# Idle-filling TensorE matmuls into spare PSUM columns at kernel start and around the last two CROSS2 groups

A Trainium2 kernel in raw Bass, reviewed for correctness before it was run.

## The reference

~~~python
import numpy as np
import jax
import jax.numpy as jnp
def _softmax(x, axis=-1):
    return jax.nn.softmax(x, axis=axis)
def _gelu(x):
    return jax.nn.gelu(x, approximate=True)
def _silu(x):
    return jax.nn.silu(x)
def _sigmoid(x):
    return jax.nn.sigmoid(x)
def _layernorm(x, axis=-1, eps=1e-05):
    m = jnp.mean(x, axis=axis, keepdims=True)
    v = jnp.var(x, axis=axis, keepdims=True)
    return (x - m) / jnp.sqrt(v + eps)
def _scatter_add(tgt, idx, src, axis=0):
    return tgt.at[idx].add(src)
def _segment_sum(src, seg, n):
    return jax.ops.segment_sum(src, seg, n)
kernel_name = 'mk_xattn_seq_d2_seqx_r8_9d7c83'
def setup_inputs(seed: int=0):
    np.random.seed(seed)
    _w = jnp.asarray
    def _rec_inputs():
        import jax
        import jax.numpy as jnp
        _rk = jax.random.key(seed)
        x = 7.22e-05 + 1 * jax.random.normal(jax.random.fold_in(_rk, 1), (32, 64, 128), jnp.float32)
        _lenS = 64 - jax.random.randint(jax.random.fold_in(_rk, 7), (32,), 0, max(1, 64 // 4) + 1, jnp.int32)
        _lenS2 = 64 - jax.random.randint(jax.random.fold_in(_rk, 8), (32,), 0, max(1, 64 // 4) + 1, jnp.int32)
        _ctx_768P = jax.random.normal(jax.random.fold_in(_rk, 11), (32, 16, 96), jnp.float32)
        _ctx_768c = jax.random.dirichlet(jax.random.fold_in(_rk, 511), 0.3 * jnp.ones((16,), jnp.float32), (32, 64))
        _ctx_768t = jnp.einsum('bsk,bkd->bsd', _ctx_768c, _ctx_768P)
        _ctx_768t = _ctx_768t * jax.lax.rsqrt(jnp.mean(jnp.square(_ctx_768t)) + 1e-12) * 0.953939
        ctx_768 = 0.000651243 + 0.998673 * (_ctx_768t + 0.3 * jax.random.normal(jax.random.fold_in(_rk, 611), (32, 64, 96), jnp.float32))
        return (x, ctx_768)
    x, ctx_768 = _rec_inputs()
    def _L0_xattn_setup():
        import jax, jax.numpy as jnp
        import numpy as np
        HEADS = 16
        D_HEAD = 64
        EPS = 1e-05
        def _ln(x, g, b):
            m = jnp.mean(x, axis=-1, keepdims=True)
            v = jnp.var(x, axis=-1, keepdims=True)
            return (x - m) * jax.lax.rsqrt(v + EPS) * g + b
        def _attn(xq, xc, Wq, Wk, Wv, Wo, bo):
            B, N, _ = xq.shape
            S = xc.shape[1]
            q = (xq @ Wq).reshape(B, N, HEADS, D_HEAD)
            k = (xc @ Wk).reshape(B, S, HEADS, D_HEAD)
            v = (xc @ Wv).reshape(B, S, HEADS, D_HEAD)
            scale = D_HEAD ** (-0.5)
            scores = jnp.einsum('bnhd,bshd->bhns', q, k) * scale
            attn = jax.nn.softmax(scores, axis=-1)
            out = jnp.einsum('bhns,bshd->bnhd', attn, v).reshape(B, N, HEADS * D_HEAD)
            return out @ Wo + bo
        def _geglu_ff(x, Wp, bp, Wf, bf):
            h = x @ Wp + bp
            a, gate = jnp.split(h, 2, axis=-1)
            return a * jax.nn.gelu(gate, approximate=False) @ Wf + bf
        key = jax.random.key(seed)
        ks = jax.random.split(key, 16)
        dim, ctx, inner, ffin = (128, 96, HEADS * D_HEAD, 4 * 128)
        def w(k, i, o):
            return jax.random.normal(k, (i, o), jnp.float32) * i ** (-0.5)
        inp = {'x': jax.random.normal(ks[0], (4, 256, dim), jnp.float32), 'context': jax.random.normal(ks[1], (4, 77, ctx), jnp.float32), 'Wq1': w(ks[2], dim, inner), 'Wk1': w(ks[3], dim, inner), 'Wv1': w(ks[4], dim, inner), 'Wo1': w(ks[5], inner, dim), 'bo1': jnp.zeros((dim,), jnp.float32), 'Wq2': w(ks[6], dim, inner), 'Wk2': w(ks[7], ctx, inner), 'Wv2': w(ks[8], ctx, inner), 'Wo2': w(ks[9], inner, dim), 'bo2': jnp.zeros((dim,), jnp.float32), 'Wp': w(ks[10], dim, 2 * ffin), 'bp': jnp.zeros((2 * ffin,), jnp.float32), 'Wf': w(ks[11], ffin, dim), 'bf': jnp.zeros((dim,), jnp.float32), 'g1': jnp.ones((dim,), jnp.float32), 'b1': jnp.zeros((dim,), jnp.float32), 'g2': jnp.ones((dim,), jnp.float32), 'b2': jnp.zeros((dim,), jnp.float32), 'g3': jnp.ones((dim,), jnp.float32), 'b3': jnp.zeros((dim,), jnp.float32)}
        return inp
    _L0_xattn_all = _L0_xattn_setup()
    _L0_xattn_in = {k: v for k, v in _L0_xattn_all.items() if k in ('Wq1', 'Wk1', 'Wv1', 'Wo1', 'bo1', 'Wq2', 'Wk2', 'Wv2', 'Wo2', 'bo2', 'Wp', 'bp', 'Wf', 'bf', 'g1', 'b1', 'g2', 'b2', 'g3', 'b3')}
    del _L0_xattn_all
    def _L1_xattn_setup():
        import jax, jax.numpy as jnp
        import numpy as np
        LATENT = 128
        TEXT = 96
        HEADS = 16
        HEAD_DIM = LATENT // HEADS
        SCALE = HEAD_DIM ** (-0.5)
        LN_EPS = 1e-05
        key = jax.random.key(seed)
        ks = jax.random.split(key, 16)
        B, Tx, Txf = (4, 512, 32)
        def lin(k, fan_in, fan_out):
            bound = 1.0 / np.sqrt(fan_in)
            kw, kb = jax.random.split(k)
            W = jax.random.uniform(kw, (fan_in, fan_out), jnp.float32, -bound, bound)
            b = jax.random.uniform(kb, (fan_out,), jnp.float32, -bound, bound)
            return (W, b)
        Wq, bq = lin(ks[0], LATENT, LATENT)
        Wk, bk = lin(ks[1], TEXT, LATENT)
        Wv, bv = lin(ks[2], TEXT, LATENT)
        Wo, bo = lin(ks[3], LATENT, LATENT)
        W1, b1 = lin(ks[4], LATENT, 4 * LATENT)
        W2, b2 = lin(ks[5], 4 * LATENT, LATENT)
        return {'x': jax.random.normal(ks[6], (B, Tx, LATENT), jnp.float32), 'xf': jax.random.normal(ks[7], (B, Txf, TEXT), jnp.float32), 'Wq': Wq, 'bq': bq, 'Wk': Wk, 'bk': bk, 'Wv': Wv, 'bv': bv, 'Wo': Wo, 'bo': bo, 'ln_g': jnp.ones((LATENT,), jnp.float32), 'ln_b': jnp.zeros((LATENT,), jnp.float32), 'W1': W1, 'b1': b1, 'W2': W2, 'b2': b2}
    _L1_xattn_all = _L1_xattn_setup()
    _L1_xattn_in = {k: v for k, v in _L1_xattn_all.items() if k in ('Wq', 'bq', 'Wk', 'bk', 'Wv', 'bv', 'Wo', 'bo', 'ln_g', 'ln_b', 'W1', 'b1', 'W2', 'b2')}
    del _L1_xattn_all
    return {'x': x, 'ctx_768': ctx_768, 'L0_xattn_Wq1': _L0_xattn_in['Wq1'], 'L0_xattn_Wk1': _L0_xattn_in['Wk1'], 'L0_xattn_Wv1': _L0_xattn_in['Wv1'], 'L0_xattn_Wo1': _L0_xattn_in['Wo1'], 'L0_xattn_bo1': _L0_xattn_in['bo1'], 'L0_xattn_Wq2': _L0_xattn_in['Wq2'], 'L0_xattn_Wk2': _L0_xattn_in['Wk2'], 'L0_xattn_Wv2': _L0_xattn_in['Wv2'], 'L0_xattn_Wo2': _L0_xattn_in['Wo2'], 'L0_xattn_bo2': _L0_xattn_in['bo2'], 'L0_xattn_Wp': _L0_xattn_in['Wp'], 'L0_xattn_bp': _L0_xattn_in['bp'], 'L0_xattn_Wf': _L0_xattn_in['Wf'], 'L0_xattn_bf': _L0_xattn_in['bf'], 'L0_xattn_g1': _L0_xattn_in['g1'], 'L0_xattn_b1': _L0_xattn_in['b1'], 'L0_xattn_g2': _L0_xattn_in['g2'], 'L0_xattn_b2': _L0_xattn_in['b2'], 'L0_xattn_g3': _L0_xattn_in['g3'], 'L0_xattn_b3': _L0_xattn_in['b3'], 'L1_xattn_Wq': _L1_xattn_in['Wq'], 'L1_xattn_bq': _L1_xattn_in['bq'], 'L1_xattn_Wk': _L1_xattn_in['Wk'], 'L1_xattn_bk': _L1_xattn_in['bk'], 'L1_xattn_Wv': _L1_xattn_in['Wv'], 'L1_xattn_bv': _L1_xattn_in['bv'], 'L1_xattn_Wo': _L1_xattn_in['Wo'], 'L1_xattn_bo': _L1_xattn_in['bo'], 'L1_xattn_ln_g': _L1_xattn_in['ln_g'], 'L1_xattn_ln_b': _L1_xattn_in['ln_b'], 'L1_xattn_W1': _L1_xattn_in['W1'], 'L1_xattn_b1': _L1_xattn_in['b1'], 'L1_xattn_W2': _L1_xattn_in['W2'], 'L1_xattn_b2': _L1_xattn_in['b2']}
def reference(x, ctx_768, L0_xattn_Wq1, L0_xattn_Wk1, L0_xattn_Wv1, L0_xattn_Wo1, L0_xattn_bo1, L0_xattn_Wq2, L0_xattn_Wk2, L0_xattn_Wv2, L0_xattn_Wo2, L0_xattn_bo2, L0_xattn_Wp, L0_xattn_bp, L0_xattn_Wf, L0_xattn_bf, L0_xattn_g1, L0_xattn_b1, L0_xattn_g2, L0_xattn_b2, L0_xattn_g3, L0_xattn_b3, L1_xattn_Wq, L1_xattn_bq, L1_xattn_Wk, L1_xattn_bk, L1_xattn_Wv, L1_xattn_bv, L1_xattn_Wo, L1_xattn_bo, L1_xattn_ln_g, L1_xattn_ln_b, L1_xattn_W1, L1_xattn_b1, L1_xattn_W2, L1_xattn_b2):
    import jax
    import jax.numpy as jnp
    def _L0_xattn_ref(x, context, Wq1, Wk1, Wv1, Wo1, bo1, Wq2, Wk2, Wv2, Wo2, bo2, Wp, bp, Wf, bf, g1, b1, g2, b2, g3, b3):
        import jax, jax.numpy as jnp
        import numpy as np
        HEADS = 16
        D_HEAD = 64
        EPS = 1e-05
        def _ln(x, g, b):
            m = jnp.mean(x, axis=-1, keepdims=True)
            v = jnp.var(x, axis=-1, keepdims=True)
            return (x - m) * jax.lax.rsqrt(v + EPS) * g + b
        def _attn(xq, xc, Wq, Wk, Wv, Wo, bo):
            B, N, _ = xq.shape
            S = xc.shape[1]
            q = (xq @ Wq).reshape(B, N, HEADS, D_HEAD)
            k = (xc @ Wk).reshape(B, S, HEADS, D_HEAD)
            v = (xc @ Wv).reshape(B, S, HEADS, D_HEAD)
            scale = D_HEAD ** (-0.5)
            scores = jnp.einsum('bnhd,bshd->bhns', q, k) * scale
            attn = jax.nn.softmax(scores, axis=-1)
            out = jnp.einsum('bhns,bshd->bnhd', attn, v).reshape(B, N, HEADS * D_HEAD)
            return out @ Wo + bo
        def _geglu_ff(x, Wp, bp, Wf, bf):
            h = x @ Wp + bp
            a, gate = jnp.split(h, 2, axis=-1)
            return a * jax.nn.gelu(gate, approximate=False) @ Wf + bf
        x = _attn(_ln(x, g1, b1), _ln(x, g1, b1), Wq1, Wk1, Wv1, Wo1, bo1) + x
        x = _attn(_ln(x, g2, b2), context, Wq2, Wk2, Wv2, Wo2, bo2) + x
        x = _geglu_ff(_ln(x, g3, b3), Wp, bp, Wf, bf) + x
        return x
    def _L1_xattn_ref(x, xf, Wq, bq, Wk, bk, Wv, bv, Wo, bo, ln_g, ln_b, W1, b1, W2, b2):
        import jax, jax.numpy as jnp
        import numpy as np
        LATENT = 128
        TEXT = 96
        HEADS = 16
        HEAD_DIM = LATENT // HEADS
        SCALE = HEAD_DIM ** (-0.5)
        LN_EPS = 1e-05
        B, Tx, D = x.shape
        Txf = xf.shape[1]
        q = (x @ Wq + bq).reshape(B, Tx, HEADS, HEAD_DIM).transpose(0, 2, 1, 3)
        k = (xf @ Wk + bk).reshape(B, Txf, HEADS, HEAD_DIM).transpose(0, 2, 1, 3)
        v = (xf @ Wv + bv).reshape(B, Txf, HEADS, HEAD_DIM).transpose(0, 2, 1, 3)
        scores = jnp.einsum('bhqd,bhkd->bhqk', q * SCALE, k)
        probs = jax.nn.softmax(scores, axis=-1)
        attn = jnp.einsum('bhqk,bhkd->bhqd', probs, v)
        out = attn.transpose(0, 2, 1, 3).reshape(B, Tx, D)
        out = out @ Wo + bo
        mu = jnp.mean(out, axis=-1, keepdims=True)
        var = jnp.var(out, axis=-1, keepdims=True)
        h = (out - mu) * jax.lax.rsqrt(var + LN_EPS) * ln_g + ln_b
        h = jax.nn.gelu(h @ W1 + b1, approximate=False)
        ffn = h @ W2 + b2
        out = out + ffn
        return x + out
    x = _L0_xattn_ref(x, ctx_768, L0_xattn_Wq1, L0_xattn_Wk1, L0_xattn_Wv1, L0_xattn_Wo1, L0_xattn_bo1, L0_xattn_Wq2, L0_xattn_Wk2, L0_xattn_Wv2, L0_xattn_Wo2, L0_xattn_bo2, L0_xattn_Wp, L0_xattn_bp, L0_xattn_Wf, L0_xattn_bf, L0_xattn_g1, L0_xattn_b1, L0_xattn_g2, L0_xattn_b2, L0_xattn_g3, L0_xattn_b3)
    x = _L1_xattn_ref(x, ctx_768, L1_xattn_Wq, L1_xattn_bq, L1_xattn_Wk, L1_xattn_bk, L1_xattn_Wv, L1_xattn_bv, L1_xattn_Wo, L1_xattn_bo, L1_xattn_ln_g, L1_xattn_ln_b, L1_xattn_W1, L1_xattn_b1, L1_xattn_W2, L1_xattn_b2)
    return x
_drawn_inputs = setup_inputs
def setup_inputs(seed=0):
    import zlib
    import numpy as np
    out = dict(_drawn_inputs(seed))
    spreads = {'L0_xattn_bo1': (0.0, 0.1),
     'L0_xattn_bo2': (0.0, 0.1),
     'L0_xattn_bp': (0.0, 0.1),
     'L0_xattn_bf': (0.0, 0.1),
     'L0_xattn_g1': (1.0, 0.2),
     'L0_xattn_b1': (0.0, 0.1),
     'L0_xattn_g2': (1.0, 0.2),
     'L0_xattn_b2': (0.0, 0.364),
     'L0_xattn_g3': (1.0, 0.2),
     'L0_xattn_b3': (0.0, 0.1),
     'L1_xattn_ln_g': (1.0, 0.2),
     'L1_xattn_ln_b': (0.0, 0.5)}
    factors = {'L1_xattn_bq': 26.188, 'L1_xattn_bk': 64.0, 'L1_xattn_b1': 4.459, 'L1_xattn_b2': 3.097}
    for name, (base, spread) in spreads.items():
        noise = np.random.default_rng([zlib.crc32(name.encode()), seed]).standard_normal(out[name].shape)
        drawn = base * np.exp(spread * noise) if base else spread * noise
        out[name] = jnp.asarray(drawn.astype(out[name].dtype))
    for name, factor in factors.items():
        out[name] = (out[name] * factor).astype(out[name].dtype)
    return out
~~~

## The kernel before

This version passed the check below.

Parts that the change does not touch are left out, as marked.

~~~python
import concourse.bass as bass
from concourse import mybir
from contextlib import ExitStack
F32 = mybir.dt.float32
F32R = mybir.dt.float32r
ACT = mybir.ActivationFunctionType
ALU = mybir.AluOpType
AX = mybir.AxisListType
B, N, D, C = 32, 64, 128, 96
H, DH = 16, 64
H1 = D // H
FF = 4 * D
EPS = 1e-5
ROWS = 128
TILES = B * N // ROWS
T = 2
GB = T * ROWS // N
GR = T * ROWS
GROUPS = TILES // T
PAIRS = H // 2
BANK = 512
SELF, CROSS, GEGLU, CROSS2, FFN = range(5)
PHASES = 5
WARM_UP = 8
WITH_CTX = (CROSS, CROSS2)
PROJ_BY_DVE = (5, 7)
def copiers(kind, i):
    if kind == "proj":
        return (0, 1) if i in PROJ_BY_DVE else (1, 0)
    if kind == "val":
        return 1, 1
    if kind == "av":
        return (1, 0) if i % 2 == 0 else (0, 1)
    if kind in ("x", "qk", "at", "up1", "pt"):
        return 1, 0
    return 0, 1
class Step:
    def __init__(self, phase, first, turn=None, turns=1):
        self.phase, self.first, self.turn, self.turns = phase, first, turn, turns
        self.parity = first % 2
    def ahead(self, k):
        if self.first + k < GROUPS:
            return Step(self.phase, self.first + k, self.turn, self.turns)
        assert self.turn is None
        return Step(self.phase + 1, self.first + k - GROUPS) if self.phase + 1 < PHASES else None
    def before(self):
        if self.first > 0:
            return Step(self.phase, self.first - 1, self.turn, self.turns)
        return Step(SELF, GROUPS - 1) if self.phase == CROSS else None
    def is_group(self, phase, first):
        return self.turn is None and self.phase == phase and self.first == first
    def at(self, scale, offset=0):
        if self.turn is None:
            return self.first * scale + offset
        return self.turn * (2 * scale) + (self.first * scale + offset)
class Counts:
    def __init__(self):
        self.total, self.value, self.uses, self.start = {}, {}, [], {}
        self.x(SELF, 0)
        self.p(SELF, 0, range(4))
        self.x(SELF, 1)
        self.p(SELF, 0, range(4, 8))
        for p in range(PHASES):
            for g in range(GROUPS):
                self.group(p, g)
    def tick(self, name, key, n=1):
        self.total[name] = self.total.get(name, 0) + n
        self.value[(name, *key)] = self.total[name]
    def use(self, kind, p, g, i=0, staged=True):
        self.tick("full", (kind, p, g, i))
        for name, n in zip(("act", "dve"), copiers("up1" if kind == "up" and p == FFN else kind, i)):
            self.tick(name, (kind, p, g, i), n)
        if staged:
            self.uses.append((kind, p, g, i))
    def x(self, p, g):
        if p != CROSS2:
            for name in ("stats", "mean", "rstd", "biased"):
                self.tick(name, (p, g))
            if p in (SELF, CROSS) or (p == GEGLU and g < 2):
                self.tick("centred", (p, g))
            if p == FFN:
                self.tick("summed2", (p, g))
        self.tick("normed", (p, g))
        if p != CROSS2:
            self.tick("high", (p, g))
            self.tick("rest", (p, g))
        if p in WITH_CTX:
            self.tick(f"ctx{g % 2}", (p, g), 16)
            self.tick("ctx_turned", (p, g))
        self.use("x", p, g)
    def p(self, p, g, which=None):
        if p == CROSS2:
            self.qk(p, g)
            self.use("v", p, g)
# ... lines 95 to 188 left out
def attention_blocks(nc, w, out):
    cnt = Counts()
    ctx = ExitStack()
    with ctx:
        def sb(name, shape, dt=F32):
            return ctx.enter_context(nc.sbuf_tensor(name, shape, dt))
        def ps(name, shape):
            return ctx.enter_context(nc.psum_tensor(name, shape, F32))
        def sem(name):
            return ctx.enter_context(nc.semaphore(name))
        rows = sb("rows", [ROWS, TILES * D])
        rows2 = sb("rows2", [ROWS, TILES * D])
        ident = sb("ident", [128, 128])
        headmask = sb("headmask", [128, H])
        eightmask = sb("eightmask", [128, H // 2])
# ... lines 204 to 252 left out
        BIAS = 100
        FIRST_VECTORS = {G1: "L0_xattn_g1", B1_: "L0_xattn_b1", BIAS + BO1: "L0_xattn_bo1"}
        VECTORS = {G2: "L0_xattn_g2", B2_: "L0_xattn_b2", G3: "L0_xattn_g3", B3_: "L0_xattn_b3", G4: "L1_xattn_ln_g",
                   B4_: "L1_xattn_ln_b", BQ: "L1_xattn_bq", BK: "L1_xattn_bk", BP: "L0_xattn_bp", BF1: "L1_xattn_b1",
                   BIAS + BO2: "L0_xattn_bo2", BIAS + BFF: "L0_xattn_bf", BIAS + BO3: "L1_xattn_bo",
                   BIAS + BV: "L1_xattn_bv", BIAS + BLAST: "L1_xattn_b2"}
        scp = ps("scp", [128, 4, BANK])
        stage = [ps(f"stage{n}", [128, BANK]) for n in range(3)]
        out0p = ps("out0p", [128, BANK])
        full = sem("stage_full")
        act = sem("stage_copied_act")
# ... lines 264 to 314 left out
        def each_group(eng, body, looks_far=False):
            for p in range(PHASES):
                if p in (SELF, CROSS):
                    for g in range(GROUPS):
                        body(Step(p, g))
                    continue
                lead, tail = (2 if p == CROSS2 else 0), (4 if looks_far and p in (GEGLU, FFN) else 2)
                for g in range(lead):
                    body(Step(p, g))
# ... lines 324 to 329 left out
        def own_bank(kind, step):
            return kind == "down" or (kind == "up" and step.first >= 1) or \
                (kind == "x" and (step.first < 2 if step.phase == CROSS2 else step.first >= 2 and step.phase in (GEGLU, FFN)))
        def home(kind, step, i=0):
            if kind == "av" and i < 2:
# ... lines 335 to 341 left out
            end = (cnt.start[("uses", step.phase, 0)] - 1) % 3
            return (stage[(end + 1) % 3], stage[(end + 2) % 3], out0p, stage[end])[i]
        def far(s):
            starts = s.turn is None and s.first == GROUPS - 1 and s.phase in (CROSS, CROSS2)
            three = s.ahead(3) if starts or s.phase in (GEGLU, FFN) else None
            return three if three and three.phase in (GEGLU, FFN) else None
        def masked_keys(s):
            return masked_k[:, s.parity, :, :].rearrange("p (b h) n -> p b h n", b=GB)
# ... lines 350 to 373 left out
        def _(sp):
# ... lines 375 to 382 left out
                    dst, s = raw[p][key], w[f"L0_xattn_W{key}{p + 1}"]
                sp.dma_start(dst, s).then_inc(loaded_w[p][key], 16)
            load_rows(0, T, loaded_rows[0])
            load_weight(SELF, "q")
            load_weight(SELF, "k")
            load_rows(T, T, loaded_rows[1])
            load_weight(SELF, "v")
            load_rows(2 * T, TILES - 2 * T, loaded_rows[2])
            load_weight(SELF, "o")
            for key in "qkvo":
                load_weight(CROSS, key)
            for dst, name in VECTORS.items():
                load_vector(sp, dst, name, loaded_small)
            for dst, s in ((wp[:, :], w["L0_xattn_Wp"]), (w1[:, :], w["L1_xattn_W1"]),
                           (wf[:, :, :], w["L0_xattn_Wf"].rearrange("(a p) d -> p a d", p=128)),
                           (w2[:, :, :], w["L1_xattn_W2"].rearrange("(a p) d -> p a d", p=128)),
                           (wq1[:, :], w["L1_xattn_Wq"]), (wk1[:, :], w["L1_xattn_Wk"]),
                           (wv1[:, :], w["L1_xattn_Wv"]), (wo1[:, :], w["L1_xattn_Wo"])):
                sp.dma_start(dst, s).then_inc(loaded_ffn, 16)
            c = w["ctx_768"].rearrange("b n d -> (b n) d").rearrange("(t p) d -> p t d", p=ROWS)
            def load_ctx(step):
                sp.dma_start(ctx_in[step.parity][:, :, :],
                             c[:, bass.ds(step.at(T), T), :]).then_inc(ctx_loaded[step.parity], 16)
            for p in WITH_CTX:
                for g in range(2):
                    if p == CROSS2:
                        sp.wait_ge(ctx_turned, cnt.at("ctx_turned", Step(CROSS, GROUPS - 2 + g)))
                    load_ctx(Step(p, g))
                with sp.Fori(0, GROUPS // 2 - 1) as turn:
                    for g in range(2):
                        sp.wait_ge(ctx_turned, cnt.at("ctx_turned", Step(p, g, turn, GROUPS // 2 - 1)))
                        load_ctx(Step(p, g + 2, turn, GROUPS // 2 - 1))
            o = out.rearrange("b n d -> (b n) d").rearrange("(t p) d -> p t d", p=ROWS)
            def store(step):
                sp.wait_ge(dve, cnt.at("dve", step, kind="down"))
                sp.dma_start(o[:, bass.ds(step.at(T), T), :],
                             row_slice(rows2, step, 0, T).rearrange("p (t d) -> p t d", d=D)).then_inc(stored, 16)
            with sp.Fori(0, GROUPS // 2 - 1) as turn:
                store(Step(FFN, 0, turn, GROUPS // 2 - 1))
                store(Step(FFN, 1, turn, GROUPS // 2 - 1))
            store(Step(FFN, GROUPS - 2))
            store(Step(FFN, GROUPS - 1))
            sp.wait_ge(stored, 16 * GROUPS)
        @block.tensor
        def _(pe):
            def stage_for(group, kind, step, i=0):
                n = cnt.uses.index((kind, step.phase, step.first, i))
                bank = home(kind, step, i)
                if own_bank(kind, step):
                    if kind == "up" and i == 3:
                        pe.wait_ge(dve, cnt.start_of("dve", group))
                    return bank
                if kind == "up" and i == 2 and step.is_group(GEGLU, 1):
                    pe.wait_ge(added, cnt.at("added", Step(CROSS, GROUPS - 1)))
                if group is not None and (group.phase in (GEGLU, FFN) or group.is_group(CROSS2, 0)):
                    into = n - cnt.start[("uses", group.phase, group.first)]
                    if into == 2 and cnt.uses[n - 3][0] != "down":
                        pe.wait_ge(dve, cnt.start_of("dve", group))
                    if into < 3:
                        return bank
                elif group is None and n < 3:
                    return bank
                kind, p, g, i = cnt.uses[n - 3]
                turn, turns = (group.turn, group.turns) if group is not None else (None, 1)
                a, v = copiers("up1" if kind == "up" and p == FFN else kind, i)
                if a:
                    pe.wait_ge(act, cnt.at("act", Step(p, g, turn, turns), i, kind=kind))
                if v:
                    pe.wait_ge(dve, cnt.at("dve", Step(p, g, turn, turns), i, kind=kind))
                return bank
            def three(dst, weights, moving, start=True):
                (wh, wr), (mh, mr) = weights, moving
                nc.tensor.matmul(dst, wh, mh, start=start, stop=False)
                nc.tensor.matmul(dst, wh, mr, start=False, stop=False)
                return nc.tensor.matmul(dst, wr, mh, start=False, stop=True)
            def x_step(s, group):
                bank = stage_for(group, "x", s)
                pe.wait_ge(normed, cnt.at("normed", s))
                if s.phase in WITH_CTX:
                    pe.wait_ge(ctx_loaded[s.parity], cnt.at(f"ctx{s.parity}", s))
                    for t in range(T):
                        last = nc.tensor.transpose(bank[0:C, GR + t * ROWS:GR + (t + 1) * ROWS],
                                                   ctx_in[s.parity][:, t, :], ident[:, :])
                    last.then_inc(ctx_turned, 1)
                for t in range(T):
                    last = nc.tensor.transpose(bank[:, t * ROWS:(t + 1) * ROWS], xn[:, t, :], ident[:, :])
                last.then_inc(full, 1)
            def proj_step(s, group, which=range(8)):
                if which[0] == 0:
                    pe.wait_ge(rest, cnt.at("rest", s))
                for i in which:
                    if s.is_group(SELF, 0) and i % 2 == 0:
                        pe.wait_ge(rest_self, 1 + i // 2)
                    if s.is_group(CROSS, 0) and i % 4 == 0:
                        pe.wait_ge(rest_cross, 1 + i // 4)
                    weights, moving, k = ((wq_s, src[s.parity], D), (wk_s, keys_of(s), kdim[s.phase]))[i // 4]
                    bank = stage_for(group, "proj", s, i)
                    for e in range(2):
                        a = 2 * (i % 4) + e
                        last = three(bank[:, e * GR:(e + 1) * GR],
                                     [m[0:k, a * 128:(a + 1) * 128] for m in weights[s.phase]],
                                     [m[0:k, :] for m in moving])
                    last.then_inc(full, 1)
            def p_step(s, group, which=range(4)):
                par = s.parity
                if s.phase == CROSS2:
                    qk_step(s, group)
                    v_step(s, group)
                    return
                if which[0] == 0:
                    pe.wait_ge(rest, cnt.at("rest", s))
                if s.turn is None and s.first == 0 and which[0] == 0:
                    pe.wait_ge(rest_w, 1 if s.phase == GEGLU else 2)
                for i in which:
                    bank = stage_for(group, "up", s, i)
                    if s.phase == GEGLU:
                        three(bank[:, 0:GR], [m[:, i * 128:(i + 1) * 128] for m in wp_s], [m[:, :] for m in src[par]])
                        last = three(bank[:, GR:2 * GR], [m[:, FF + i * 128:FF + (i + 1) * 128] for m in wp_s],
                                     [m[:, :] for m in src[par]])
                    else:
                        last = three(bank[:, 0:GR], [m[:, i * 128:(i + 1) * 128] for m in w1_s],
                                     [m[:, :] for m in src[par]])
                    last.then_inc(full, 1)
            def qk_step(s, group):
                bank = stage_for(group, "qk", s)
                pe.wait_ge(act, cnt.at("act", s, kind="x"))
                nc.tensor.matmul(bank[:, 0:GR], wq1[:, :], xT[s.parity][:, :], start=True, stop=True)
                nc.tensor.matmul(bank[:, GR:2 * GR], wk1[:, :], cT[s.parity][:, :], start=True, stop=True)\
                    .then_inc(full, 1)
            def v_step(s, group):
                bank = stage_for(group, "v", s)
                if s.turn is None and s.first == 0:
                    pe.wait_ge(made_wv, 1)
                for b in range(GB):
                    for e in range(2):
                        last = nc.tensor.matmul(bank[64 * e:64 * e + 64, b * N:(b + 1) * N],
                                                cT[s.parity][:, b * N:(b + 1) * N],
                                                wv1_by_parity[:, e, :, :], start=True, stop=True)
                last.then_inc(full, 1)
            def scores_step(s, t):
                if t == 0:
# ... lines 524 to 528 left out
                for a in range(PAIRS):
                    for e in range(2):
                        h = slice(64 * e, 64 * e + 64)
                        for b in range(2):
                            n = slice((2 * t + b) * N, (2 * t + b + 1) * N)
                            last = nc.tensor.matmul(scp[64 * b:64 * b + 64, 2 * t + e, a * N:(a + 1) * N],
                                                    heads_of[0][h, a, n], heads_of[1][h, a, n], start=True, stop=True)
                last.then_inc(scores, 1)
            def cross2_scores_step(s, before):
# ... lines 538 to 543 left out
                for t in range(T):
                    for b in range(2):
                        for r in range(4):
                            q = slice(32 * r, 32 * r + 32)
                            last = nc.tensor.matmul(scp[64 * b:64 * b + 64, r, t * 4 * N:(t + 1) * 4 * N],
                                                    qT[s.parity][q, (2 * t + b) * N:(2 * t + b + 1) * N],
                                                    masked_keys(s)[q, 2 * t + b, :, :], start=True, stop=True)
                last.then_inc(scores, 1)
            def val_step(s, which):
# ... lines 553 to 564 left out
            def turn_step(s, t):
                pe.wait_ge(probs, cnt.at("probs", s, t))
                for c in range(2):
                    for q in range(4):
                        a = 4 * c + q
                        last = nc.tensor.transpose(scp[:, 2 * t + c, q * 128:(q + 1) * 128],
                                                   pr[t][:, a * 128:(a + 1) * 128], ident[:, :])
                    last.then_inc(turned, 1)
            def cross2_turn_step(s, t):
                pe.wait_ge(exped, cnt.at("exp", s, t))
                for c in range(2):
                    bank = stage_for(s, "pt", s, 2 * t + c)
                    for q in range(4):
                        a = 4 * c + q
                        last = nc.tensor.transpose(bank[:, q * 128:(q + 1) * 128],
                                                   pr[t][:, a * 128:(a + 1) * 128], ident[:, :])
                    last.then_inc(full, 1)
            def av_step(s, t):
# ... lines 583 to 590 left out
                for m in range(PAIRS // 2):
                    for b in range(2):
                        for e in range(2):
                            for i in range(2):
                                h = slice(64 * i, 64 * i + 64)
                                last = nc.tensor.matmul(
                                    banks[i][64 * e:64 * e + 64, m * ROWS + b * N:m * ROWS + (b + 1) * N],
                                    vt[h, 2 * t + b, (2 * m + e) * DH:(2 * m + e + 1) * DH],
                                    pt[t][h, 4 * e + m, b * N:(b + 1) * N], start=True, stop=True)
                                if (m, b, e) == (PAIRS // 2 - 1, 1, 1):
                                    last.then_inc(full, 1)
            def out_step(s, t):
# ... lines 603 to 609 left out
                for a in range(PAIRS):
                    last = nc.tensor.matmul(out0p[:, t * D:(t + 1) * D], ot[:, a // 2, a % 2, t, :],
                                            wo_w[s.phase][:, a, :], start=(a == 0), stop=(a == PAIRS - 1))
                if t == 1:
                    last.then_inc(out0, 1)
            def cross2_out_step(s, t):
                if t == 0:
                    pe.wait_ge(dve, cnt.at("dve", s, kind="v"))
                v = 2 * (H1 + 1)
                for a in range(PAIRS):
                    if a % 4 == 0:
                        pe.wait_ge(act, cnt.at("act", s, 2 * t + a // 4, kind="pt"))
                    for b in range(2):
                        last = nc.tensor.matmul(out0p[64 * b:64 * b + 64, (t * PAIRS + a) * v:(t * PAIRS + a + 1) * v],
                                                pt[t][:, a, 64 * b:64 * b + 64],
                                                vb[s.parity][:, 2 * t + b, a, :], start=True, stop=True)
                if t == 1:
                    last.then_inc(out0, 1)
            def at_step(s, group):
                bank = stage_for(group, "at", s)
                pe.wait_ge(atted, cnt.at("atted", s))
                for t in range(T):
                    last = nc.tensor.transpose(bank[:, t * ROWS:(t + 1) * ROWS], att[:, t, :], ident[:, :])
                last.then_inc(full, 1)
            def wo_step(s, group):
                bank = stage_for(group, "wo", s)
                pe.wait_ge(act, cnt.at("act", s, kind="at"))
                for t in range(T):
                    last = nc.tensor.matmul(bank[:, t * D:(t + 1) * D], attT[:, t * ROWS:(t + 1) * ROWS],
                                            wo1[:, :], start=True, stop=True)
                last.then_inc(full, 1)
            def group(s):
                one, two = s.ahead(1), s.ahead(2)
                if s.phase in (GEGLU, FFN) or s.is_group(CROSS2, 0):
                    pe.wait_ge(act, cnt.start_of("act", s))
                    pe.wait_ge(dve, cnt.start_of("dve", s) - 1)
                if s.phase in (SELF, CROSS):
                    before, last = s.before(), one.phase == GEGLU
                    if s.is_group(CROSS, 0):
                        pe.wait_ge(loaded_ffn, 16 * 8)
                    scores_step(s, 0)
                    if before:
                        out_step(before, 0)
                    scores_step(s, 1)
                    if before:
                        out_step(before, 1)
                    if last:
                        p_step(one, s, (0, 1))
                    else:
                        proj_step(one, s)
                    val_step(s, (0, 1))
                    turn_step(s, 0)
                    val_step(s, (2,))
                    turn_step(s, 1)
                    val_step(s, (3,))
                    av_step(s, 0)
                    if last:
                        p_step(one, s, (2, 3))
                    x_step(two, s)
                    av_step(s, 1)
                    if last:
                        out_step(s, 0)
                        out_step(s, 1)
                elif s.phase == CROSS2:
                    before, last = s.before(), one.phase != CROSS2
                    if before:
                        cross2_turn_step(before, 1)
                    if not last:
                        qk_step(one, s)
                    if before:
                        cross2_out_step(before, 1)
                    if not last:
                        v_step(one, s)
                        x_step(two, s)
                    cross2_turn_step(s, 0)
                    if before:
                        at_step(before, s)
                    cross2_out_step(s, 0)
                    if before:
                        wo_step(before, s)
                    if not last:
                        cross2_scores_step(one, s)
                    else:
                        cross2_turn_step(s, 1)
                        p_step(one, s, (0, 1))
                        cross2_out_step(s, 1)
                        x_step(two, s)
                        at_step(s, s)
                        p_step(one, s, (2, 3))
                        wo_step(s, s)
                else:
                    if one:
                        p_step(one, s, (0, 1))
                    if two:
                        x_step(two, s)
                    if one and one.phase == s.phase:
                        p_step(one, s, (2, 3))
                    bank = home("down", s)
                    wd = wf if s.phase == GEGLU else w2
                    for t in range(T):
                        for i in range(FF // 128):
                            last = nc.tensor.matmul(bank[:, t * D:(t + 1) * D],
                                                    hid[s.parity][:, i, t * ROWS:(t + 1) * ROWS], wd[:, i, :],
                                                    start=(i == 0), stop=(i == FF // 128 - 1))
                    last.then_inc(full, 1)
                    if one and one.phase == CROSS2:
                        cross2_scores_step(one, None)
            pe.wait_ge(made_ident, 2)
            for _ in range(WARM_UP):
                nc.tensor.matmul(out0p[:, 0:128], ident[:, :], ident[:, :], start=True, stop=True)
            x_step(Step(SELF, 0), None)
            proj_step(Step(SELF, 0), None, range(4))
            x_step(Step(SELF, 1), None)
            proj_step(Step(SELF, 0), None, range(4, 8))
            each_group(pe, group)
        @block.scalar
        def _(sc):
            def copy(dst, s):
                return nc.scalar.activation(dst, s, ACT.Copy)
            def x_step(s):
                sc.wait_ge(full, cnt.at("full", s, kind="x"))
                bank = home("x", s)
                if s.phase == CROSS2:
                    last = copy(xT[s.parity][:, :], bank[:, 0:GR])
                else:
                    g = {SELF: G1, CROSS: G2, GEGLU: G3, FFN: G4}[s.phase]
                    if s.is_group(CROSS, 0):
                        sc.wait_ge(loaded_small, 16 * len(VECTORS))
                    last = nc.scalar.activation(xT[s.parity][:, :], bank[:, 0:GR], ACT.Identity,
                                                scale=cols[:, g:g + 1], bias=cols[:, g + 1:g + 2])
                if s.phase in WITH_CTX:
                    last = copy(cT[s.parity][:, :], bank[0:C, GR:2 * GR])
                last.then_inc(act, 1)
                if s.phase == CROSS2:
                    return
                sc.wait_ge(act, cnt.at("act", s, kind="x"))
                last = copy(src[s.parity][0][:, :], xT[s.parity][:, :])
                if s.phase == CROSS:
                    last = copy(ctx_src[s.parity][0][:, :], cT[s.parity][:, :])
                last.then_inc(high, 1)
            def p_step(s, which=range(4)):
                par = s.parity
                if s.phase in (SELF, CROSS):
                    for i in which:
                        if i in PROJ_BY_DVE:
                            continue
                        sc.wait_ge(full, cnt.at("full", s, i, kind="proj"))
                        copy(*proj_copy(s, i)).then_inc(act, 1)
                elif s.phase == CROSS2:
                    sc.wait_ge(full, cnt.at("full", s, kind="qk"))
                    bank = home("qk", s)
                    nc.scalar.activation(qT[par][:, :], bank[:, 0:GR], ACT.Identity, bias=cols[:, BQ:BQ + 1])
                    nc.scalar.activation(kT[par][:, :], bank[:, GR:2 * GR], ACT.Identity,
                                         bias=cols[:, BK:BK + 1]).then_inc(act, 1)
                else:
                    for i in which:
                        sc.wait_ge(full, cnt.at("full", s, i, kind="up"))
                        bank = home("up", s, i)
                        if s.phase == GEGLU:
                            if i >= 2:
                                sc.wait_ge(dve, cnt.at("dve", s, i - 2, kind="up"))
                            nc.scalar.activation(ge[i % 2][:, :], bank[:, GR:2 * GR], ACT.Gelu,
                                                 bias=cols[:, BP + 4 + i:BP + 5 + i]).then_inc(gelued, 1)
                        else:
                            nc.scalar.activation(hid[par][:, i, :], bank[:, 0:GR], ACT.Gelu,
                                                 bias=cols[:, BF1 + i:BF1 + i + 1]).then_inc(act, 1)
            def exp_step(s, t):
                sc.wait_ge(shifted, cnt.at("shifted", s, t))
                nc.scalar.activation(pr[t][:, :], pr[t][:, :], ACT.Exp, scale=scale[s.phase]).then_inc(exped, 1)
            def load_table(function):
                nc.scalar.activation(seen_act[:, :], ident[:, 0:1], function)
            def pt_step(s, t):
                sc.wait_ge(turned, cnt.at("turned", s, t, 0))
                copy(pt[t][:, 0:4, :], scp[:, 2 * t, :].rearrange("p (q n) -> p q n", q=4)).then_inc(pt_act, 1)
            def cross2_pt_step(s, t):
                for c in range(2):
                    sc.wait_ge(full, cnt.at("full", s, 2 * t + c, kind="pt"))
                    copy(pt[t][:, 4 * c:4 * c + 4, :],
                         home("pt", s, 2 * t + c)[:, :].rearrange("p (q n) -> p q n", q=4)).then_inc(act, 1)
            def val_step(s, which):
                for u in which:
                    sc.wait_ge(full, cnt.at("full", s, u, kind="val"))
# ... lines 792 to 881 left out
        def _(ve):
# ... lines 883 to 887 left out
            def stats_step(s):
                buf = rows2 if s.phase == FFN else rows
                for t in range(T):
                    last = nc.vector.bn_stats(stats[s.parity][:, t, :], row_slice(buf, s, t))
# ... lines 892 to 900 left out
            def norm_step(s, turned=None):
# ... lines 902 to 907 left out
                ve.wait_ge(rooted, cnt.at("rstd", s))
                buf = rows2 if s.phase == FFN else rows
                for t in range(T):
                    last = nc.vector.tensor_scalar(xn[:, t, :], row_slice(buf, s, t), mv[s.parity][:, t, 0:1],
# ... lines 912 to 957 left out
            def cross2_norm_step(s):
                ve.wait_ge(out0, cnt.at("out0", s))
                o = out0p[:, 0:T * H * (H1 + 1)].rearrange("p (x v) -> p x v", v=H1 + 1)
                r = rc[:, :, :].rearrange("p t h -> p (t h)")[:, :, None]
                nc.vector.reciprocal(r, o[:, :, H1:H1 + 1]).then_inc(normr, 1)
# ... lines 963 to 981 left out
            def out_step(s):
                ve.wait_ge(out0, cnt.at("out0", s))
                r = row_slice(rows, s, 0, T)
                nc.vector.tensor_tensor(r, out0p[:, 0:T * D], r, ALU.add).then_inc(added, 1)
            def wo_step(s):
                ve.wait_ge(full, cnt.at("full", s, kind="wo"))
# ... lines 988 to 991 left out
            def group(s):
# ... lines 993 to 1020 left out
                elif s.phase == CROSS2:
                    before, last = s.before(), one.phase != CROSS2
                    if two.phase == FFN:
                        stats_step(two)
                    cross2_max_step(s, 0)
                    cross2_shift_step(s, 0, before)
                    if two.phase == FFN:
                        norm_step(two, one)
                    cross2_max_step(s, 1)
# ... lines 1030 to 1076 left out
            stats_step(Step(SELF, 2))
            each_group(ve, group, looks_far=True)
        @block.gpsimd
        def _(gp):
            nc.gpsimd.memset(ident[:, :], 0.0).then_inc(made_ident, 1)
            gp.wait_ge(made_ident, 1)
            nc.gpsimd.affine_select(out=ident[:, :], in_=ident[:, :], compare_op=ALU.not_equal, fill=1.0, base=0,
                                    pattern=[[-1, 128]], channel_multiplier=1).then_inc(made_ident, 1)
            nc.gpsimd.memset(neghalf[:, :], -0.5).then_inc(made_half, 1)
# ... lines 1086 to 1089 left out
            def bias_step(s):
# ... lines 1091 to 1095 left out
                else:
                    gp.wait_ge(loaded_small, 16 * len(VECTORS))
                buf = rows2 if s.phase == FFN else rows
                r = row_slice(buf, s, 0, T)
                r3 = r.rearrange("p (t d) -> p t d", t=T)
                b = {SELF: BO1, CROSS: BO2, GEGLU: BFF, FFN: BLAST}[s.phase]
                nc.gpsimd.tensor_tensor(r3, r3, bias[:, None, b, :].to_broadcast([ROWS, T, D]), ALU.add)\
                    .then_inc(biased, 1)
                if s.phase == FFN:
                    gp.wait_ge(biased, cnt.at("biased", s))
                    nc.gpsimd.tensor_tensor(r, r, row_slice(rows, s, 0, T), ALU.add).then_inc(summed2, 1)
# ... lines 1107 to 1147 left out
            def group(s):
                one, two = s.ahead(1), s.ahead(2)
                three = far(s)
                if s.phase in (SELF, CROSS) or (s.phase == CROSS2 and two.phase == FFN):
                    rstd_step(two)
                if s.phase in (SELF, CROSS):
# ... lines 1154 to 1208 left out
            gp.wait_ge(made_vb, 6)
            each_group(gp, group, looks_far=True)
_OUTS = [((B, N, D), "float32")]
def kernel(**inputs):
# ... lines 1213 to 1218 left out
    for name, value in inputs.items():
        a = _np.ascontiguousarray(value)
        arrays[f"in_{name}_dram"] = a
        aps[name] = nc.dram_tensor(f"in_{name}_dram", a.shape, _mybir.dt.from_np(a.dtype), kind="ExternalInput").ap()
    outs = [nc.dram_tensor(f"out_{i}_dram", shape, _mybir.dt.from_np(_np.dtype(dtype)), kind="ExternalOutput").ap()
# ... lines 1224 to 1228 left out
~~~

## The change

The change aims to keep the TensorE clock from falling back to half rate where the engine would otherwise wait. A helper, `keep_warm`, issues throwaway identity matmuls into the last 128 columns of `out0p`, which the cross-attention output does not use. It replaces the warm-up loop at the start, adds a second burst after the first `x_step`, and adds bursts in the two CROSS2 groups that lead into FFN. No result should change, because nothing reads as data what the bursts write there.

~~~diff
--- before.py
+++ after.py
@@ -20,9 +20,9 @@
 PAIRS = H // 2
 BANK = 512
 SELF, CROSS, GEGLU, CROSS2, FFN = range(5)
 PHASES = 5
-WARM_UP = 8
+WARM_UP = 12
 WITH_CTX = (CROSS, CROSS2)
 PROJ_BY_DVE = (5, 7)
 def copiers(kind, i):
     if kind == "proj":
@@ -449,8 +449,11 @@
                     pe.wait_ge(act, cnt.at("act", Step(p, g, turn, turns), i, kind=kind))
                 if v:
                     pe.wait_ge(dve, cnt.at("dve", Step(p, g, turn, turns), i, kind=kind))
                 return bank
+            def keep_warm(n):
+                for _ in range(n):
+                    nc.tensor.matmul(out0p[:, BANK - 128:BANK], ident[:, :], ident[:, :], start=True, stop=True)
             def three(dst, weights, moving, start=True):
                 (wh, wr), (mh, mr) = weights, moving
                 nc.tensor.matmul(dst, wh, mh, start=start, stop=False)
                 nc.tensor.matmul(dst, wh, mr, start=False, stop=False)
@@ -679,18 +682,25 @@
                     if before:
                         cross2_out_step(before, 1)
                     if not last:
                         v_step(one, s)
+                        if two.phase == FFN:
+                            keep_warm(8)
                         x_step(two, s)
+                    if last:
+                        keep_warm(4)
                     cross2_turn_step(s, 0)
                     if before:
                         at_step(before, s)
                     cross2_out_step(s, 0)
                     if before:
                         wo_step(before, s)
                     if not last:
+                        if two.phase == FFN:
+                            keep_warm(4)
                         cross2_scores_step(one, s)
                     else:
+                        keep_warm(4)
                         cross2_turn_step(s, 1)
                         p_step(one, s, (0, 1))
                         cross2_out_step(s, 1)
                         x_step(two, s)
@@ -714,11 +724,11 @@
                     last.then_inc(full, 1)
                     if one and one.phase == CROSS2:
                         cross2_scores_step(one, None)
             pe.wait_ge(made_ident, 2)
-            for _ in range(WARM_UP):
-                nc.tensor.matmul(out0p[:, 0:128], ident[:, :], ident[:, :], start=True, stop=True)
+            keep_warm(WARM_UP)
             x_step(Step(SELF, 0), None)
+            keep_warm(WARM_UP)
             proj_step(Step(SELF, 0), None, range(4))
             x_step(Step(SELF, 1), None)
             proj_step(Step(SELF, 0), None, range(4, 8))
             each_group(pe, group)
~~~

## The check

The check is the build for the chip, then a run in the instruction-level simulator with its race detector on. The run must end, and the outputs must be finite and agree with the reference within bounds. The ways it can end:

A. it passes
B. a data race: two accesses to the same memory (SBUF, PSUM or DRAM) that nothing orders, a PSUM bank conflict among them
C. a semaphore race: a wait that different increments can meet, or an increment or clear that is not ordered with a wait and can change what the wait sees
D. deadlock or hang: instructions wait on each other for ever, whether the build finds the cycle, the simulator stops, or the run times out
E. NaN or inf turns up in an output or on the way
F. wrong values: finite, but they differ from the reference by more than the check allows
G. a read of memory that was never written or still holds another tile's data, or an access out of bounds
H. the build refuses the kernel: no space, an operand or instruction that the hardware rules do not allow, or a check of the builder such as low-precision accumulation
I. the chip stops the program with an error

## The review, before the run

**Sizes.** `TILES` is 16, `T` is 2 and `GROUPS` is 8. In CROSS2, `two.phase == FFN` holds for groups 6 and 7, and `last` is group 7. Both groups run in the unrolled tail, so `s.ahead(2)` meets no turn assertion.

**Columns.** `keep_warm` writes `out0p[:, BANK - 128:BANK]`, columns 384 to 511, on all 128 partitions. `cross2_out_step` uses `v = 18` and 16 slots, so columns 0 to 287. The bytes are disjoint and no live value is overwritten.

**Written-bits.** `start=True` clears the bits of the whole bank. The CROSS2 matmuls into `out0p` are all single `start=True, stop=True` groups, so no open sum is lost. The accumulating `out_step` of SELF and CROSS is not interleaved with any burst.

**Semaphores.** `keep_warm` increments nothing, so every count in `Counts` still matches. TensorE runs in order, and no wait was added that could form a cycle.

**Start of kernel.** Both `WARM_UP` bursts follow `pe.wait_ge(made_ident, 2)`. No other engine has an `out0` increment to act on yet. Safe.

**Bursts after `wo_step(before, s)`.** In group 6 and in the `else` of group 7, these follow `at_step(before, s)`, which waits on `atted`. VectorE has therefore finished normalising `before`. `cross2_out_step(s, 0)` does not increment `out0`; only `t == 1` does. No reader of `out0p` is active. Safe.

**Early bursts.** These deserve the least trust. In group 6 (`before` is group 5) the TensorE order is:

- `cross2_out_step(before, 1)`, whose last matmul does `last.then_inc(out0, 1)`
- `v_step(one, s)`
- `keep_warm(8)`
- `x_step(two, s)`, then `cross2_turn_step(s, 0)`
- `at_step(before, s)`, with `pe.wait_ge(atted, ...)`

That `out0` increment releases VectorE's `cross2_norm_step(before)`. It waits on `out0`, then reads `out0p[:, 0:T * H * (H1 + 1)]`, columns 0 to 287, on all partitions, starting with `reciprocal`. The first wait on TensorE proving those reads are over is `atted` in `at_step`, which comes after the burst.

Could `v_step` order it by accident? Its `stage_for` waits on the use three places earlier. In TensorE order the uses are `pt` 2, `pt` 3, `qk`, `v`, so that use is group 5's `pt` 2. `copiers("pt")` is `(1, 0)`, a ScalarE copy that precedes `out0`. It says nothing about VectorE's later read. The `made_wv` wait applies only to group 0.

In group 7, `keep_warm(4)` stands before `cross2_turn_step(s, 0)`, again after `cross2_out_step(before, 1)` and before `at_step(before, s)`. There `qk_step`, `v_step` and `x_step` are skipped, so the burst follows the `out0` increment directly.

So a TensorE write and a VectorE read of the same bank and all four quadrants are unordered, twice. Disjoint columns do not help: the Trainium skill's PSUM page says a collision is judged by bank and 32-partition quadrant, and that disjoint columns of one bank still collide. The version before kept this discipline on `out0p` in CROSS2: `cross2_out_step(s, 0)` came only after `at_step` had waited on `atted`.

**Other surfaces.** `ident` is only read once made. The [128, 128] fp32 output lies within one bank, as in the old warm-up. FFN's `up` into `out0p` begins with later groups and is issued after all bursts. There is no new allocation and no numeric change.

The remaining doubt is whether the race detector compares banks or only bytes. A byte-only detector would let this through.

A 0.13, B 0.81, C 0.01, D 0.01, E 0.005, F 0.01, G 0.01, H 0.005, I 0.01

Forecast: B

## The result

The version failed with a data race.

~~~text
PsumBankConflict: PSUM bank conflict (core 0): DVE READ(out0p) and the earlier PE WRITE(out0p) both use PSUM bank 7, partitions 0-31, and nothing orders them: the earlier instruction is PE instruction #4404 and engine DVE is only synchronized with PE instructions through #4396. Two engines may not access one 2048-byte PSUM bank within the same 32-partition quadrant at the same time, reads included and whether or not their bytes overlap (here partitions 0-127 on PE and 0-127 on DVE): the bank is one single-ported RAM per partition and the hardware does not arbitrate. On trn2 the NEFF runs to completion and NRT reports TRAINIUM_NC_ERROR_TYPE_PSUM_COLLISION (NRT_EXEC_COMPLETED_WITH_ERR, code 1004), a colliding read can return corrupted data and a colliding Activation or DVE write is mostly dropped; measured for every pairing of a PE write, an Activation read or write and a DVE read or write in one block, clean across quadrants and across banks. Order the two with a semaphore wait, or put them on different banks. (neuron-cc's scheduler fences such pairs, in a pass concourse does not run; Tile serializes the accesses to each PSUM bank.)
Prior Instruction I-5200 :  PE Matmult out=[dt.float32@out0p_set+384:[[512, 128], [1, 128]]] in=[dt.float32@ident_set:[[128, 128], [1, 128]], dt.float32@ident_set:[[128, 128], [1, 128]]] start_tensor_calc=True stop_tensor_calc=True tile_size=(128, 128) tile_position=(0, 0) 
Current Instruction I-7602 : DVE Reciprocal wait:S[out0]>=22 out=[dt.float32@rc_set:[[32, 128], [1, 32]]] in=[dt.float32@out0p_set+8:[[512, 128], [9, 32]]]  update:S[normr]++1
~~~

## The repair

A later version passed the same check. Against the failing version:

~~~diff
--- before.py
+++ after.py
@@ -444,28 +444,30 @@
                     return bank
                 kind, p, g, i = cnt.uses[n - 3]
                 turn, turns = (group.turn, group.turns) if group is not None else (None, 1)
                 a, v = copiers("up1" if kind == "up" and p == FFN else kind, i)
                 if a:
                     pe.wait_ge(act, cnt.at("act", Step(p, g, turn, turns), i, kind=kind))
                 if v:
                     pe.wait_ge(dve, cnt.at("dve", Step(p, g, turn, turns), i, kind=kind))
                 return bank
-            def keep_warm(n):
+            def keep_warm(bank, n):
                 for _ in range(n):
-                    nc.tensor.matmul(out0p[:, BANK - 128:BANK], ident[:, :], ident[:, :], start=True, stop=True)
+                    nc.tensor.matmul(bank[:, 0:128], ident[:, :], ident[:, :], start=True, stop=True)
             def three(dst, weights, moving, start=True):
                 (wh, wr), (mh, mr) = weights, moving
                 nc.tensor.matmul(dst, wh, mh, start=start, stop=False)
                 nc.tensor.matmul(dst, wh, mr, start=False, stop=False)
                 return nc.tensor.matmul(dst, wr, mh, start=False, stop=True)
             def x_step(s, group):
                 bank = stage_for(group, "x", s)
+                if group is not None and group.phase == CROSS2 and s.phase == FFN:
+                    keep_warm(bank, 8)
                 pe.wait_ge(normed, cnt.at("normed", s))
                 if s.phase in WITH_CTX:
                     pe.wait_ge(ctx_loaded[s.parity], cnt.at(f"ctx{s.parity}", s))
                     for t in range(T):
                         last = nc.tensor.transpose(bank[0:C, GR + t * ROWS:GR + (t + 1) * ROWS],
                                                    ctx_in[s.parity][:, t, :], ident[:, :])
                     last.then_inc(ctx_turned, 1)
                 for t in range(T):
                     last = nc.tensor.transpose(bank[:, t * ROWS:(t + 1) * ROWS], xn[:, t, :], ident[:, :])
@@ -568,21 +570,24 @@
             def turn_step(s, t):
                 pe.wait_ge(probs, cnt.at("probs", s, t))
                 for c in range(2):
                     for q in range(4):
                         a = 4 * c + q
                         last = nc.tensor.transpose(scp[:, 2 * t + c, q * 128:(q + 1) * 128],
                                                    pr[t][:, a * 128:(a + 1) * 128], ident[:, :])
                     last.then_inc(turned, 1)
             def cross2_turn_step(s, t):
-                pe.wait_ge(exped, cnt.at("exp", s, t))
                 for c in range(2):
                     bank = stage_for(s, "pt", s, 2 * t + c)
+                    if c == 0 and s.is_group(CROSS2, GROUPS - 1):
+                        keep_warm(bank, 6)
+                    if c == 0:
+                        pe.wait_ge(exped, cnt.at("exp", s, t))
                     for q in range(4):
                         a = 4 * c + q
                         last = nc.tensor.transpose(bank[:, q * 128:(q + 1) * 128],
                                                    pr[t][:, a * 128:(a + 1) * 128], ident[:, :])
                     last.then_inc(full, 1)
             def av_step(s, t):
                 if t == 0:
                     banks = [home("av", s, i) for i in range(2)]
                 else:
@@ -677,35 +682,28 @@
                     before, last = s.before(), one.phase != CROSS2
                     if before:
                         cross2_turn_step(before, 1)
                     if not last:
                         qk_step(one, s)
                     if before:
                         cross2_out_step(before, 1)
                     if not last:
                         v_step(one, s)
-                        if two.phase == FFN:
-                            keep_warm(8)
                         x_step(two, s)
-                    if last:
-                        keep_warm(4)
                     cross2_turn_step(s, 0)
                     if before:
                         at_step(before, s)
                     cross2_out_step(s, 0)
                     if before:
                         wo_step(before, s)
                     if not last:
-                        if two.phase == FFN:
-                            keep_warm(4)
                         cross2_scores_step(one, s)
                     else:
-                        keep_warm(4)
                         cross2_turn_step(s, 1)
                         p_step(one, s, (0, 1))
                         cross2_out_step(s, 1)
                         x_step(two, s)
                         at_step(s, s)
                         p_step(one, s, (2, 3))
                         wo_step(s, s)
                 else:
                     if one:
@@ -719,21 +717,21 @@
                     for t in range(T):
                         for i in range(FF // 128):
                             last = nc.tensor.matmul(bank[:, t * D:(t + 1) * D],
                                                     hid[s.parity][:, i, t * ROWS:(t + 1) * ROWS], wd[:, i, :],
                                                     start=(i == 0), stop=(i == FF // 128 - 1))
                     last.then_inc(full, 1)
                     if one and one.phase == CROSS2:
                         cross2_scores_step(one, None)
             pe.wait_ge(made_ident, 2)
-            keep_warm(WARM_UP)
+            keep_warm(out0p, WARM_UP)
             x_step(Step(SELF, 0), None)
-            keep_warm(WARM_UP)
+            keep_warm(out0p, WARM_UP)
             proj_step(Step(SELF, 0), None, range(4))
             x_step(Step(SELF, 1), None)
             proj_step(Step(SELF, 0), None, range(4, 8))
             each_group(pe, group)
         @block.scalar
         def _(sc):
             def copy(dst, s):
                 return nc.scalar.activation(dst, s, ACT.Copy)
             def x_step(s):
~~~

## Which parts matter

Each of these was run through the same check:

- only the part of the repair at lines 686 to 690 (from `if two.phase == FFN:`) of the failing version: passed the check
- only the part of the repair at lines 698 to 702 (from `if two.phase == FFN:`) of the failing version: failed with a data race, as before

## Why

**The fault.** Two bursts write `out0p` while VectorE may still be reading it. In group 6 it is `keep_warm(8)` under `if two.phase == FFN:`, and in group 7 it is `keep_warm(4)` under the first `if last:`. Both write `out0p[:, BANK - 128:BANK]`, columns 384 to 511.

**Which burst the tool met.** The reader is the `Reciprocal` with `wait:S[out0]>=22`. TensorE raises `out0` once per group at `t == 1`: 8 times in SELF, 8 in CROSS, then once per CROSS2 group. The value 22 is 16 + 6, which is CROSS2 group 5. So the read belongs to `cross2_norm_step` for group 5. Its operand starts at column 8 and takes 32 elements with a step of 9, so it ends at column 287.

TensorE's order in group 6, where `before` is group 5, is:

1. `cross2_out_step(before, 1)`, whose last matmul raises `out0` to 22 and releases the reciprocal.
2. `v_step(one, s)`.
3. `keep_warm(8)`, which writes the same bank.
4. `x_step(two, s)`, `cross2_turn_step(s, 0)`, then `at_step(before, s)`, which waits on `atted`.

The reciprocal's wait covers TensorE only up to work issued before the burst. The tool says so: DVE is synchronised through #4396 and the write is #4404. In the other direction, TensorE does not wait on `atted` for group 5 until step 4. Nothing therefore orders step 3 with the reciprocal. The columns are disjoint, but the rule is per 2048-byte bank and 32-partition quadrant.

The other bursts cannot be the named write. The start bursts come long before this `out0` value. The second burst of group 6 and all those of group 7 follow `at_step` for group 5.

In group 7 the early `keep_warm(4)` has the same shape, with `before` as group 6 and `out0` at 23. No message names it.

**The repair.** Lines 686 to 690 of the failing version hold both early bursts. That part of the repair, which deletes them, passed on its own, and it removes the cause: the unordered writes are gone. In that run the start bursts and the two later bursts still wrote `out0p`, so they are not at fault.

Deleting only the later bursts, at lines 698 to 702, failed as before. Those bursts come after `at_step(before, s)` and were already ordered.

The rest of the repair is not needed for the check. Giving `keep_warm` a bank, and placing bursts in `x_step` and `cross2_turn_step`, puts warming back at places where the check passes. There the bank comes from `stage_for`, which in groups 6 and 7 first waits for the copiers of the use three places earlier. The bank is about to be overwritten by transposes in any case. Moving `pe.wait_ge(exped, ...)` below the burst lets the burst fill that wait, and the transposes still follow it. The start bursts merely move to columns 0 to 127.

**Not settled.** The two early bursts were only removed together, so no run shows the group 7 one failing alone. The instruction numbering is not printed, so which of the eight matmuls is #4404 is not certain. No run above gives timings. The VectorE lines that raise `atted` are left out.

## On a chip

It would do harm if the two accesses overlap in time. The Trainium skill's PSUM page reports that a TensorE write and a VectorE read in one bank and quadrant raise `PSUM_COLLISION` (status 1004) even at disjoint columns, and that colliding reads mostly return wrong data, so softmax denominators could be corrupted. This rests on that page and the tool message; this kernel was not run on a chip.

## The review in hindsight

The review forecast B, and the result is B, at the place it trusted least. The deciding step was to follow `out0p` from the matmul that does `last.then_inc(out0, 1)` to the first TensorE wait proving the reader done, "`atted` in `at_step`, which comes after the burst". It also closed the escape through `v_step`: `stage_for` there waits on a ScalarE copy of `pt` 2, which says nothing about VectorE.

Its division of the bursts matches the runs of parts. It called the later ones safe, and removing only those did not help. It called the early ones unordered, and removing only those passed.

Its one open doubt was whether the detector compares banks or bytes. The message settles that: "reads included and whether or not their bytes overlap". Its claim of two unordered places is confirmed for group 6 only; for group 7 it remains a reading of the code.

## What to carry to other kernels

When throwaway TensorE work is pointed at spare columns of a PSUM bank, treat it as a write to the whole bank in every quadrant it covers. List each point where TensorE releases another engine to read or write that bank, then find the first TensorE wait proving that engine has finished; TensorE must not write the same quadrants of the bank between the two, unless that engine also waits, before its access, for that write or a later TensorE matmul. Here the version with bursts in that gap failed, while the one that kept only the start bursts and those after the `atted` wait, in the same columns, passed.
